# A change to a kernel

A Trainium2 kernel in raw Bass. Each change is traced through the code before it is run; then its result is given, and at the end why.

## The inputs

From the reference program:

~~~python
kernel_name = 'mk_adaln_d1_jaxref_r8_9aa6c8'
~~~

The reference program's inputs, by name, type and shape:

~~~text
L0_attn_u: float32 [4, 512, 256]
L0_attn_W_in: float32 [4640, 256]
L0_attn_conv_w: float32 [4352, 1, 4]
L0_attn_conv_b: float32 [4352]
L0_attn_z_bias: float32 [256]
L0_attn_D: float32 [32]
L0_attn_W_out: float32 [256, 256]
L0_ffn_W1: float32 [1024, 256]
L0_ffn_W2: float32 [256, 1024]
L0_ffn_W3: float32 [1024, 256]
L0_c: float32 [4, 256]
L0_wmod: float32 [256, 1536]
~~~

## The kernel

This version passes the check below. Parts that the changes do not touch are left out, as marked.

~~~python
from contextlib import ExitStack
import concourse.bass as bass
from concourse import mybir
F32 = mybir.dt.float32
F32R = mybir.dt.float32r
BF16 = mybir.dt.bfloat16
ALU = mybir.AluOpType
ACT = mybir.ActivationFunctionType
P = 128
B, L, D = 4, 512, 256
# ... lines 11 to 16 stand in the diff
JH = 4
NG = NH // JH
GT = 4
GC = JH * HD
NM = HID // P
BANK = 512
EPS = 1e-5
# ... lines 24 to 27 left out
def adaln_ssm_ffn_kernel(nc, u, w_bc, w_x, w_a, w_z, conv, d_rows, z_bias, w_out, w13, w2, c_t, wmod,
                         consts, out, sums_d, gates_d):
    with ExitStack() as ctx:
        def sb(name, shape, dt, where=ctx):
            return where.enter_context(nc.sbuf_tensor(name, shape, dt))
        def sem(name):
            return ctx.enter_context(nc.semaphore(name))
        ps = ctx.enter_context(nc.psum_tensor("ps", [P, 8, BANK], F32))
# ... lines 36 to 45 stand in the diff
        gates = sb("gates", [P, B, 2, D], F32)
        shift = sb("shift", [P, 2, KT, B], F32)
        scale1 = sb("scale1", [P, 2, KT, B], F32)
        stats = sb("stats", [P, CH, 6], F32)
        meanvar = sb("meanvar", [P, CH, 2], F32)
        vareps = sb("vareps", [P, CH], F32)
        rstd = sb("rstd", [P, CH], F32)
# ... lines 53 to 56 left out
        u_sb = sb("u_sb", [P, TT, D], F32, reg_a)
# ... lines 58 to 61 left out
        h32 = sb("h32", [P, 2, KT, L], F32, reg_a)
# ... lines 63 to 67 left out
        reg_b = ExitStack()
        sums = sb("sums", [P, JH, L], F32, reg_b)
        c_sb = sb("c_sb", [P, KT, B], F32, reg_b)
        c_exp = sb("c_exp", [P, KT, B], F32, reg_b)
        c_silu = sb("c_silu", [P, KT, B], F32, reg_b)
        p_tok = sb("p_tok", [P, TT, NH], F32, reg_b)
        e_tok = sb("e_tok", [P, TT, NH], F32, reg_b)
        dec = sb("dec", [P, NV, B, NH], F32, reg_b)
        conv_sb = sb("conv_sb", [P, NG * GT + 2, TAPS + 1], F32, reg_b)
        d_sb = sb("d_sb", [P, NH], F32, reg_b)
        wg_raw = sb("wg_raw", [P, GT, KT, P], F32, reg_b)
        wg_hi = sb("wg_hi", [P, GT, KT, P], F32R, reg_b)
        wg_lo = sb("wg_lo", [P, GT, KT, P], F32R, reg_b)
        cw_act = sb("cw_act", [P, GT, 2], F32, reg_b)
# ... lines 82 to 101 stand in the diff
        yv = sb("yv", [P, CH, D], F32)
        u2 = sb("u2", [P, CH, D], F32)
        sz = sb("sz", [P, KT, L], F32)
        gy = sb("gy", [P, KT, L], F32)
        hid_lo = sb("hid_lo", [P, NM, L], F32R)
        hid = sb("hid", [P, 2, L], F32)
        silu_sb = sb("silu_sb", [P, 2, L], F32)
        xn2 = sb("xn2", [P, CH, D], F32)
        h32b = sb("h32b", [P, KT, L], F32)
        h2_hi = sb("h2_hi", [P, KT, L], F32R)
        h2_lo = sb("h2_lo", [P, KT, L], F32R)
# ... lines 113 to 125 stand in the diff
        up_mm silu_done hid_done hhi2 hlo2 down_mm out_mul x2_done
        """.split()
        s = {n: sem(n) for n in names}
        block = ctx.enter_context(nc.Block())
        @block.sync
        def _(sp):
            def load(dst, src, name):
                sp.dma_start(dst, src).then_inc(s[name], 16)
            u_b = u.rearrange("(b c p) d -> b p c d", b=B, p=P)
            out_b = out.rearrange("(b c p) d -> b p c d", b=B, p=P)
            load(c_sb[:], c_t, "ld_c")
            load(u_sb[:, 0:CH, :], u_b[0], "ld_u0")
            load(cst[:], consts, "ld_cst")
            load(wmod_sb[:, :, 0:2 * D], wmod[:, :, 0:2 * D], "ld_wmod")
            load(wx_raw[:], w_x, "ld_wx")
            load(u_sb[:, CH:2 * CH, :], u_b[1], "ld_u1")
            load(wa_sb[:], w_a, "ld_wa")
            load(u_sb[:, 2 * CH:3 * CH, :], u_b[2], "ld_u2")
            load(conv_sb[:], conv, "ld_conv")
            load(u_sb[:, 3 * CH:, :], u_b[3], "ld_u3")
            load(wg_raw[:], w_bc[0], "ld_wg")
            load(wmod_sb[:, :, 2 * D:], wmod[:, :, 2 * D:], "ld_wmod2")
            load(d_sb[:], d_rows, "ld_d")
            load(wz_raw[:], w_z, "ld_wz")
            load(zb_sb[:], z_bias, "ld_zb")
            load(wo_sb[:], w_out, "ld_wo")
            load(stage[:], w13, "ld_w13")
            sp.wait_ge(s["sumsT_ev"], 1)
            for c in range(CH):
                sp.dma_start(sums_d.rearrange("(b h) (c l) -> c h b l", b=B, c=CH)[c],
                             sums_t[c * NH:(c + 1) * NH, :].rearrange("h (b l) -> h b l", b=B)).then_inc(s["st_sums"], 16)
            sp.wait_ge(s["st_sums"], 16 * CH)
            def load_sums(g, b, first=False):
                q = g * B + b
                for j in range(JH):
                    if not first:
# ... lines 162 to 170 stand in the diff
            sp.dma_start(gates_d, xn[0:B, 0, 0:2, :].rearrange("b k d -> b (k d)")).then_inc(s["st_gates"], 16)
            sp.wait_ge(s["st_gates"], 16)
            for b in range(B):
                sp.dma_start(gates[:, b].rearrange("p k d -> p (k d)"),
                             gates_d[b:b + 1, :].to_broadcast([P, 2 * D])).then_inc(s["ld_gates"], 16)
            for b in range(1, B):
                load_sums(0, b)
            with sp.Fori(1, NG - 1) as g:
# ... lines 179 to 182 left out
            for b in range(B):
                load_sums(NG - 1, b)
                if b == 0:
                    sp.wait_ge(s["w13_split"], NM)
                    load(stage[:, 0:NM * D], w2, "ld_w2")
            sp.wait_ge(s["xd_done"], NG * B)
            sp.wait_ge(s["proj"], NG * B * GT)
            for b in range(B):
                if b:
                    sp.wait_ge(s["x1_done"], 2 * b)
                load(u2[:], u_b[b], "ld_res")
            for b in range(B - 1):
                sp.wait_ge(s["x2_done"], SLOTS + CH * (b + 1))
                sp.dma_start(out_b[b], x_tok[:, b * CH:(b + 1) * CH, :]).then_inc(s["st_out"], 16)
            for c in range(CH):
                t = (B - 1) * CH + c
                sp.wait_ge(s["x2_done"], SLOTS + t + 1)
                sp.dma_start(out_b[B - 1][:, c, :], x_tok[:, t, :]).then_inc(s["st_out"], 16)
            sp.wait_ge(s["st_out"], 16 * (B - 1 + CH))
        @block.tensor
        def _(pe):
            mm = nc.tensor.matmul
# ... lines 205 to 252 left out
            def x_transposes(b):
                for xt in range(2):
                    n = 2 * b + xt
                    pe.wait_ge(s["xtaps"], 3 * (n + 1))
                    if n >= 2:
                        pe.wait_ge(s["xtok_ev"], n - 1)
# ... lines 259 to 262 left out
            def proj(g, b, t):
                n = (g * B + b) * GT + t
                if not (isinstance(g, int) and g == 0 and b == 0):
                    pe.wait_ge(s["taps"], (n - GT + 1) * 3)
                if b == 0:
                    pe.wait_ge(s["w_split"], (g * GT + t) * 2 + 2)
# ... lines 269 to 272 left out
                i.then_inc(s["proj"], 1)
            pe.wait_ge(s["ld_cst"], 16)
            norm_transposes(0)
            pe.wait_ge(s["ld_wmod"], 16)
# ... lines 277 to 279 left out
            pe.wait_ge(s["ld_wa"], 16)
# ... lines 281 to 289 left out
            proj(0, 0, 0)
            pe.wait_ge(s["ld_wmod2"], 16)
# ... lines 292 to 294 left out
            mm(ps[:, 7, :], triu, sp_a[:].rearrange("p b c h -> p (b c h)"), start=True,
               stop=True).then_inc(s["ptok_mm"], 1)
            pe.wait_ge(s["xtok_ev"], 2 * B)
            for c in range(CH - 1):
                for t in range(CH - 1 - c):
                    v = V0[c] + t
                    o = ps[:, 4 + v // 3, (v % 3) * B * NH:(v % 3 + 1) * B * NH]
                    i = mm(o, strict, sp_a[:, :, c, :], start=True, stop=(t == 0))
                    for k in range(t):
                        i = mm(o, ones, sp_a[:, :, c + 1 + k, :], start=False, stop=(k == t - 1))
            i.then_inc(s["dk_mm"], 1)
            def b_transposes(q, b, p, first):
                pe.wait_ge(s["taps"], 12 * q + 3 * (p + 1))
                if not first or p:
                    pe.wait_ge(s["bt_ev"], 2 * q + p)
                for c in range(CH - 1):
                    i = nc.tensor.transpose(ps[:, 6, c * P:(c + 1) * P],
                                            acc[:, b % 2, p, c * P:(c + 1) * P], ident)
                i.then_inc(s["bt"], 1)
            def scores(q, b, p, first):
                pe.wait_ge(s["taps"], 12 * q + 3 * (3 + p))
                if not first or p:
# ... lines 317 to 330 stand in the diff
                for p in range(2):
                    for c in range(CH - 1):
                        n = CH - 1 - c
                        o = ps[:, 6, 3 * P + p * 48 + c * 16:3 * P + (p + 1) * 48]
                        i = mm(o, b_tok[:, p, c * P:(c + 1) * P],
                               xds[:, b % 2, V0[c]:V0[c] + n, 16 * p:16 * (p + 1)],
                               start=(c == 0), stop=(c == CH - 2))
                i.then_inc(s["state"], 1)
            def inter(q, b, first):
                pe.wait_ge(s["st_copy"], 2 * q + 2)
                if not first:
                    pe.wait_ge(s["yoff_done"], q)
                    pe.wait_ge(s["y_mid"], q)
                for c in range(1, CH):
                    for p in range(2):
                        i = mm(ps[GC:2 * GC, 7, c * P:(c + 1) * P], st_sb[:, p, c - 1, :],
                               acc[:, b % 2, 2 + p, c * P:(c + 1) * P], start=(p == 0), stop=(p == 1))
                i.then_inc(s["inter"], 1)
# ... lines 349 to 359 stand in the diff
                pe.sem_inc(s["pe_waits"], 1)
                for c in range(CH):
                    rows = 2 * GC if c else GC
                    i = nc.tensor.transpose(ps[:, 7, c * 2 * GC:c * 2 * GC + rows],
                                            yt_sb[0:rows, c * P:(c + 1) * P], cst[0:rows, 0, 0:rows])
                i.then_inc(s["y_tok"], 1)
            def w2_transform(n):
                if n < 2:
                    pe.wait_ge(s["taps"], 3 * (NG * B * GT - GT + n + 1))
                else:
                    pe.wait_ge(s["mixed"], NG * B * JH)
                mm(ps[:, n, :], hadamard, stage[:, NM * D + n * BANK:NM * D + (n + 1) * BANK], start=True,
                   stop=True).then_inc(s["w2_mm"], 1)
            def z_project(b, zt):
                if not isinstance(b, int):
# ... lines 375 to 379 left out
                for kt in range(KT):
                    x0 = ht_hi[:, kt, bass.ds(b * L, L)]
                    x1 = ht_lo[:, kt, bass.ds(b * L, L)]
                    i = split_mm(ps[:, zt, :], wz_hi[:, zt, kt, :], wz_lo[:, zt, kt, :], x0, x1, kt == 0, kt == KT - 1)
                i.then_inc(s["z_mm"], 1)
            def step(g, b, gq=None, gr=None):
                bq, br = (b - 1) % B, (b - 2) % B
# ... lines 387 to 390 left out
                if not project:
                    pe.wait_ge(s["bfly"], 6)
                    pe.wait_ge(s["wz_split"], 2)
# ... lines 394 to 447 left out
            def yT_transposes(b, bank):
                if isinstance(b, int):
                    src = x_tok[:, b * CH:(b + 1) * CH, :]
                    pe.wait_ge(s["y_done"], (NG - 1) * B + b + 1)
                else:
                    src = yv
# ... lines 454 to 509 left out
            pe.wait_ge(s["taps"], NG * B * GT * 3)
# ... lines 511 to 514 left out
            pe.wait_ge(s["ld_wo"], 16)
# ... lines 516 to 528 left out
        def _(act):
            af = nc.scalar.activation
            act.wait_ge(s["ld_c"], 16)
            af(c_exp[:], c_sb[:], ACT.Exp, scale=-1.0).then_inc(s["c_exp_done"], 1)
            def h_parts(b):
                act.wait_ge(s["lnT_mm"], b + 1)
                for kt in range(KT):
# ... lines 536 to 539 left out
                    af(h32[:, b % 2, kt, :], ps[:, 2 + kt, :], ACT.Identity, bias=shift[:, 0, kt, b:b + 1],
                       scale=scale1[:, 0, kt, b:b + 1]).then_inc(s["h32_done"], 1)
                for kt in range(KT):
                    act.wait_ge(s["h32_done"], KT * b + kt + 1)
                    nc.scalar.copy(ht_hi[:, kt, b * L:(b + 1) * L], h32[:, b % 2, kt, :]).then_inc(s["hhi_done"], 1)
            def x_tap(b):
                for xt in range(2):
# ... lines 547 to 549 left out
                    af(acc[:, n // GT, n % GT, :], ps[:, xt, :], ACT.Identity, bias=w[:, TAPS:TAPS + 1],
                       scale=w[:, TAPS - 1:TAPS]).then_inc(s["xtap"], 1)
            def x_evacuate(b):
                for xt in range(2):
                    n = 2 * b + xt
                    act.wait_ge(s["xT_mm"], n + 1)
                    nc.scalar.copy(x_tok[:, b * CH:(b + 1) * CH, xt * P:(xt + 1) * P],
                                   ps[:, 4 + xt, :].rearrange("p (c m) -> p c m", c=CH)).then_inc(s["xtok_ev"], 1)
            act.wait_ge(s["mod_ev"], 2)
            act.wait_ge(s["ld_conv"], 16)
# ... lines 560 to 567 left out
            af(a_abs[:], ps[:, 6, :], ACT.Abs).then_inc(s["abs_done"], 1)
            act.wait_ge(s["abs_done"], 1)
            af(a_exp[:], a_abs[:], ACT.Exp, scale=-1.0).then_inc(s["aexp_done"], 1)
            act.wait_ge(s["aexp_done"], 1)
            af(a_exp[:], a_exp[:], ACT.Ln, bias=1.0).then_inc(s["aln_done"], 1)
            x_evacuate(B - 1)
            def last_tap(g, b, t):
                n = (g * B + b) * GT + t
                act.wait_ge(s["proj"], n + 1)
                af(acc[:, b % 2, t, :], ps[:, PROJ_BANK[t], :], ACT.Identity, bias=cw_act[:, t, 1:2],
                   scale=cw_act[:, t, 0:1]).then_inc(s["tap0"], 1)
            nc.scalar.copy(cw_act[:], conv_sb[:, 0:GT, TAPS - 1:TAPS + 1]).then_inc(s["cwa"], 1)
            act.wait_ge(s["xT_mm"], 2 * B)
            act.wait_ge(s["cwa"], 1)
            last_tap(0, 0, 0)
            act.wait_ge(s["p_copy"], 1)
            af(e_tok[:].rearrange("p t h -> p (t h)"), ps[:, 7, :], ACT.Exp, scale=-1.0).then_inc(s["e_done"], 1)
            act.wait_ge(s["dk_mm"], 1)
            for k in range(2):
                i = af(dec[:, 3 * k:3 * k + 3, :, :].rearrange("p v b h -> p (v b h)"), ps[:, 4 + k, 0:3 * B * NH],
                       ACT.Exp, scale=-1.0)
            i.then_inc(s["dec_done"], 1)
            act.wait_ge(s["sumsT_mm"], 1)
            nc.scalar.copy(sums_t[:], ps[:, 6, :]).then_inc(s["sumsT_ev"], 1)
# ... lines 592 to 607 stand in the diff
                    act.wait_ge(s["y_tok"], r)
                nc.scalar.copy(yt_sb[GC:2 * GC, P:], ps[GC:2 * GC, 7, P:]).then_inc(s["yt_ev"], 1)
            def intra_evacuate(r):
                act.wait_ge(s["intra"], r + 1)
                nc.scalar.copy(yt_sb[0:GC, :], ps[0:GC, 7, :]).then_inc(s["yt_ev"], 1)
            def w2_upper(n):
# ... lines 614 to 616 left out
            def step(g, b, attend=True, project=True, gq=None, gr=None, first=False):
                bq = (b - 1) % B
                q = gq * B + bq if attend else None
                first_r = isinstance(gr, int) and gr == 0 and b == 2
                if project and b == 0:
                    if attend:
                        act.wait_ge(s["tap0"], g * (GT * B))
# ... lines 624 to 655 stand in the diff
            last_tap(0, 0, 1)
            act.wait_ge(s["gate_mm"], 1)
            act.wait_ge(s["lnT_mm"], B)
# ... lines 659 to 664 stand in the diff
            with act.Fori(1, NG) as g:
                for b in range(B):
                    step(g, b, gq=(g - 1 if b == 0 else g), gr=(g - 1 if b < 2 else g))
            step(None, 0, gq=NG - 1, gr=NG - 1, project=False)
            def silu_gate(b):
                for zt in range(2):
                    act.wait_ge(s["z_mm"], 2 * b + zt + 1)
                    if not (isinstance(b, int) and b == 0):
                        act.wait_ge(s["gated"], KT * (b - 1) + zt + 1)
                    af(sz[:, zt, :], ps[:, zt, :], ACT.Silu, bias=zb_sb[:, zt:zt + 1]).then_inc(s["silu_z"], 1)
            def h2_parts(b):
                for kt in range(KT):
                    act.wait_ge(s["lnT2"], KT * b + kt + 1)
                    af(h32b[:, kt, :], ps[:, 6 + kt, :], ACT.Identity, bias=shift[:, 1, kt, bass.ds(b, 1)],
                       scale=scale1[:, 1, kt, bass.ds(b, 1)]).then_inc(s["h32b_done"], 1)
# ... lines 680 to 682 left out
            def hidden(b):
                for m in range(NM):
                    n = b * NM + m
                    act.wait_ge(s["up_mm"], n + 1)
                    af(silu_sb[:, m % 2, :], ps[:, m % 2, :], ACT.Silu).then_inc(s["silu_done"], 1)
                    act.wait_ge(s["hid_done"], n + 1)
                    nc.scalar.copy(hid_hi[:, m, :], hid[:, m % 2, :]).then_inc(s["hhi2"], 1)
            act.wait_ge(s["ld_zb"], 16)
# ... lines 691 to 705 left out
        def _(dve):
            ts = nc.vector.tensor_scalar
            tt = nc.vector.tensor_tensor
# ... lines 709 to 714 left out
            tt(c_silu[:], c_sb[:], c_exp[:], ALU.mult).then_inc(s["c_silu_done"], 1)
            dve.wait_ge(s["c_silu_done"], 1)
            def statistics(src, n, names):
                st, ag, ep, rs, done = names
                for c in range(CH):
                    nc.vector.bn_stats(stats[:, c, :], src[:, c, :]).then_inc(s[st], 1)
                for c in range(CH):
                    dve.wait_ge(s[st], n * CH + c + 1)
                    dve.sem_inc(s["dve_waits"], 1)
# ... lines 724 to 726 left out
            def normalise(src, dst, n, names):
                st, ag, ep, rs, done = names
                dve.wait_ge(s[rs], n + 1)
                for c in range(CH):
                    ts(dst[:, c, :], src[:, c, :], meanvar[:, c, 0:1], rstd[:, c:c + 1], ALU.subtract,
                       ALU.mult).then_inc(s[done], 1)
# ... lines 733 to 741 left out
            def taps(a, bank, w, name, n, between=()):
# ... lines 743 to 760 left out
            def gate_rows():
                size, sign = (xn[0:B, i, 0:2, :].rearrange("b k d -> b (k d)") for i in range(2))
                dve.wait_ge(s["gate_abs"], 1)
                ts(sign, ps[0:B, 2, :], 0.0, 2.0, ALU.is_ge, ALU.mult).then_inc(s["gate_sign"], 1)
                ts(size, size, 0.25, None, ALU.max).then_inc(s["gate_sign"], 1)
                dve.wait_ge(s["gate_sign"], 2)
                stt(size, sign, -1.0, size, ALU.add, ALU.mult).then_inc(s["gate_ev"], 1)
            statistics1(0)
            normalise1(0)
            dve.wait_ge(s["ld_wx"], 16)
            nc.vector.tensor_copy(wx_hi[:], wx_raw[:]).then_inc(s["wx_split"], 1)
            dve.wait_ge(s["wx_split"], 1)
            tt(wx_lo[:], wx_raw[:], wx_hi[:].bitcast(F32), ALU.subtract).then_inc(s["wx_split"], 1)
# ... lines 774 to 779 left out
            dve.wait_ge(s["ld_conv"], 16)
            x_taps(0)
            normalise1(3)
            for b in range(1, B):
                x_taps(b)
            dve.wait_ge(s["aln_done"], 1)
            stt(sp_a[:].rearrange("p b c h -> p (b c h)"), ps[:, 6, :], 0.0, a_exp[:], ALU.max,
                ALU.add).then_inc(s["sp_done"], 1)
            modulation(1)
# ... lines 789 to 804 stand in the diff
                    src = ps[NS * a:NS * (a + 1), 6, 3 * P:3 * P + 96].rearrange("n (p t w) -> n p t w", p=2, t=3)
                    for p in range(2):
                        k = 2 * HD * p + HD * a
                        i = nc.vector.tensor_copy(st_sb[NS * a:NS * (a + 1), p, :, k:k + HD],
                                                  src[:, p, :, HD * a:HD * (a + 1)])
                    i.then_inc(s["st_copy"], 1)
            def y_combine(gq, q, b):
                x = x_tok[:, b * CH:(b + 1) * CH, bass.ds(gq * GC, GC)]
                x_later = x_tok[:, b * CH + 1:(b + 1) * CH, bass.ds(gq * GC, GC)]
                y = ps[:, 7, 0:2 * P].rearrange("p (c k w) -> p c k w", c=CH, k=2)
                def from_earlier():
                    dve.wait_ge(s["y_tok"], q + 1)
                    e = e_tok[:, b * CH + 1:(b + 1) * CH, bass.ds(gq * JH, JH)]
                    tt(y_off[:].rearrange("p c (j e) -> p c j e", j=JH),
                       y[:, 1:, 1].rearrange("p c (j e) -> p c j e", j=JH),
                       e.unsqueeze(3).to_broadcast([P, 3, JH, HD]), ALU.mult).then_inc(s["yoff_done"], 1)
                def inside():
                    dve.wait_ge(s["xd_done"], q + 1)
                    tt(x, y[:, :, 0], x, ALU.add).then_inc(s["y_mid"], 1)
                def total():
                    dve.wait_ge(s["yoff_done"], q + 1)
                    dve.wait_ge(s["y_mid"], q + 1)
                    tt(x_later, x_later, y_off[:], ALU.add).then_inc(s["y_done"], 1)
                return from_earlier, inside, total
            def w2_lower(n):
# ... lines 830 to 832 left out
                tt(w, ps[:, n, :], h.bitcast(F32), ALU.subtract).then_inc(s["w2_split"], 1)
            def step(g, b, attend=True, project=True, gq=None, gr=None, first=False):
                bq = (b - 1) % B
                q = gq * B + bq if attend else None
                if project and b == 0:
                    if attend:
                        dve.wait_ge(s["taps"], g * (3 * GT * B))
                    nc.vector.tensor_copy(cw_dve[:], conv_sb[:, bass.ds(g * GT, GT), 0:3]).then_inc(s["cwd"], 1)
                if project:
                    if b == 0:
# ... lines 843 to 850 stand in the diff
                else:
                    w2_lower(0)
                    for y_step in y_steps:
# ... lines 854 to 869 stand in the diff
                step(0, b, gq=0, gr=(None if b == 1 else 0), first=(b == 1))
            with dve.Fori(1, NG) as g:
                for b in range(B):
                    step(g, b, gq=(g - 1 if b == 0 else g), gr=(g - 1 if b < 2 else g))
            step(None, 0, gq=NG - 1, gr=NG - 1, project=False)
            def gate(b):
                for kt in range(KT):
                    dve.wait_ge(s["yT_mm"], KT * b + kt + 1)
                    dve.wait_ge(s["silu_z"], KT * b + kt + 1)
                    if not (isinstance(b, int) and b == 0):
                        dve.wait_ge(s["oproj"], 2 * b)
                    bank = 4 if isinstance(b, int) and b == 0 else 2
                    tt(gy[:, kt, :], ps[:, bank + kt, :], sz[:, kt, :], ALU.mult).then_inc(s["gated"], 1)
            def residual1(b):
                dve.wait_ge(s["ld_gates"], 16 * B)
                dve.wait_ge(s["ld_res"], (b + 1) * 16)
                ga = gates[:, bass.ds(b, 1), 0, :].to_broadcast([P, 2, D])
                bank = 4 if isinstance(b, int) and b == 0 else 2
                for h in range(2):
# ... lines 889 to 891 left out
                    if not (isinstance(b, int) and b == 0):
                        dve.wait_ge(s["x1_done"], n - 1)
                    tt(ga_out[:, h], o, ga, ALU.mult).then_inc(s["res_mul"], 1)
# ... lines 895 to 899 left out
            def statistics2(b):
                dve.wait_ge(s["ld_c"], 16)
# ... lines 902 to 912 left out
            def hidden(b):
                for m in range(NM):
# ... lines 915 to 917 left out
                    tt(hid[:, m % 2, :], ps[:, 2 + m % 2, :], silu_sb[:, m % 2, :], ALU.mult).then_inc(s["hid_done"], 1)
# ... lines 919 to 921 left out
            def hidden_low(n, m):
                dve.wait_ge(s["hhi2"], n + 1)
                tt(hid_lo[:, m, :], hid[:, m % 2, :], hid_hi[:, m, :].bitcast(F32), ALU.subtract).then_inc(s["hlo2"], 1)
            def residual2(b, c):
# ... lines 926 to 930 left out
                tt(t, ps[:, 4 + c % 2, 0:D].unsqueeze(1), gates[:, bass.ds(b, 1), 1, :], ALU.mult).then_inc(s["out_mul"], 1)
                dve.wait_ge(s["out_mul"], SLOTS + n + 1)
                tt(x, x, t, ALU.add).then_inc(s["x2_done"], 1)
# ... lines 934 to 947 left out
            for name in ("hlo2", "out_mul", "x2_done"):
                dve.sem_inc(s[name], SLOTS)
# ... lines 950 to 967 left out
        def _(pool):
            gp = nc.gpsimd
            def await_unit(name, value):
                pool.wait_ge(s[name], value)
                pool.sem_inc(s["pool_waits"], 1)
            gp.memset(minus_half[:], -0.5).then_inc(s["half_set"], 1)
            gp.memset(rstd[:], 1.0).then_inc(s["half_set"], 1)
            pool.wait_ge(s["half_set"], 2)
# ... lines 976 to 981 stand in the diff
                gp.tensor_copy(wg_hi[:, t], wg_raw[:, t]).then_inc(s["w_split"], 1)
                await_unit("w_split", n + 1)
                gp.tensor_tensor(wg_lo[:, t], wg_raw[:, t], wg_hi[:, t].bitcast(F32), ALU.subtract).then_inc(s["w_split"], 1)
            def inverse_root(n, eps_name, name):
                await_unit(eps_name, n + 1)
                gp.tensor_tensor(rstd[:], vareps[:], minus_half[:], ALU.pow).then_inc(s[name], 1)
            def h_low(b):
                for kt in range(KT):
                    pool.wait_ge(s["hhi_done"], KT * b + kt + 1)
                    gp.tensor_tensor(ht_lo[:, kt, b * L:(b + 1) * L], h32[:, b % 2, kt, :],
                                     ht_hi[:, kt, b * L:(b + 1) * L].bitcast(F32), ALU.subtract).then_inc(s["hlo_done"], 1)
# ... lines 993 to 997 left out
            pool.wait_ge(s["ld_wg"], 16)
            for t in range(GT):
                split_tile(0, t)
            pool.wait_ge(s["ld_wz"], 16)
            gp.tensor_copy(wz_hi[:], wz_raw[:]).then_inc(s["wz_split"], 1)
            pool.wait_ge(s["wz_split"], 1)
            gp.tensor_tensor(wz_lo[:], wz_raw[:], wz_hi[:].bitcast(F32), ALU.subtract).then_inc(s["wz_split"], 1)
            pool.wait_ge(s["ld_d"], 16)
            def scale_x(gq, q, b, first, second):
                if not first:
                    await_unit("state", q)
                for c in range(CH - 1):
                    n = CH - 1 - c
                    xc = x_tok[:, b * CH + c:b * CH + c + 1, bass.ds(gq * GC, GC)]
                    x4 = xc.rearrange("p t (j e) -> p t j e", j=JH).to_broadcast([P, n, JH, HD])
                    d4 = dec[:, V0[c]:V0[c] + n, b, bass.ds(gq * JH, JH)].unsqueeze(3).to_broadcast([P, n, JH, HD])
                    o4 = xds[:, b % 2, V0[c]:V0[c] + n, :].rearrange("p t (j e) -> p t j e", j=JH)
                    gp.tensor_tensor(o4, x4, d4, ALU.mult).then_inc(s["xds_done"], 1)
                if not (first or second):
                    await_unit("intra", q - 1)
                x = x_tok[:, b * CH:(b + 1) * CH, bass.ds(gq * GC, GC)]
# ... lines 1019 to 1034 stand in the diff
                scale_x(gq, q, bq, first, isinstance(q, int) and q == 1)
                for j in range(JH):
                    mask(q, j)
                    if j == 1 and ffn_tile is not None:
                        split_ffn(ffn_tile)
                    if split and j % 2:
                        if j == 1:
                            await_unit("ld_wg", (g + 2) * 16)
                        for t in range(j - 1, j + 1):
                            await_unit("proj", (g * B + B - 1) * GT + t + 1)
# ... lines 1045 to 1050 stand in the diff
                if isinstance(m, int):
                    pool.wait_ge(s["ld_w13"], 16)
                    pool.wait_ge(s["xp_mm"], 2 * B)
                    pool.wait_ge(s["hlo_done"], KT * B)
                    pool.wait_ge(s["a_mm"], B)
                    pool.wait_ge(s["st_gates"], 16)
                hi, lo, raw = (w[:, bass.ds(m, 1)] for w in (w13_hi, w13_lo, w13r))
                gp.tensor_copy(hi, raw).then_inc(s["w13_hi_done"], 1)
                await_unit("w13_hi_done", m + 1)
                gp.tensor_tensor(lo, raw, hi.bitcast(F32), ALU.subtract).then_inc(s["w13_split"], 1)
# ... lines 1061 to 1065 left out
            half = [stage[:, 0:NM * D], stage[:, NM * D:]]
            def butterfly(k):
                w = 1 << k
                src = half[k % 2].rearrange("p (n e w d) -> p n e (w d)", e=2, w=w, d=D)
                dst = half[1 - k % 2].rearrange("p (n e w d) -> p n e (w d)", e=2, w=w, d=D)
                if k:
                    pool.wait_ge(s["bfly"], 2 * k)
                gp.tensor_tensor(dst[:, :, 0], src[:, :, 0], src[:, :, 1], ALU.add).then_inc(s["bfly"], 1)
                gp.tensor_tensor(dst[:, :, 1], src[:, :, 0], src[:, :, 1], ALU.subtract).then_inc(s["bfly"], 1)
# ... lines 1075 to 1081 left out
            def y_values(b):
                gp.tensor_copy(yv[:], x_tok[:, bass.ds(b * CH, CH), :]).then_inc(s["yv_done"], 1)
            inverse_root(0, "eps2", "rs2")
            inverse_root(1, "eps2", "rs2")
            with pool.Fori(2, B) as b:
                await_unit("yT_mm", KT * b)
                y_values(b)
                inverse_root(b, "eps2", "rs2")
def _layout(i):
    import numpy as np
    f = {k: np.asarray(v) for k, v in i.items()}
    w_in = f["L0_attn_W_in"]
    conv_w = f["L0_attn_conv_w"][:, 0, :]
    nb = NH * NS
# ... lines 1096 to 1098 left out
    bt = tiles(w_in[D:D + nb]).reshape(P, NG, 2, KT, P)
    ct = tiles(w_in[D + nb:D + 2 * nb]).reshape(P, NG, 2, KT, P)
    taps = np.concatenate([conv_w, f["L0_attn_conv_b"][:, None]], axis=1)
    xc = taps[:D].reshape(2, P, TAPS + 1)
    bc = taps[D:D + nb].reshape(NG, 2, P, TAPS + 1)
    cc = taps[D + nb:].reshape(NG, 2, P, TAPS + 1)
    groups = np.concatenate([bc, cc], axis=1).reshape(NG * GT, P, TAPS + 1)
    w1, w3 = (tiles(f[n]) for n in ("L0_ffn_W1", "L0_ffn_W3"))
    n = np.arange(P)
    had = np.array([[1.0]])
# ... lines 1109 to 1115 stand in the diff
        "w_x": tiles(w_in[:D]),
        "w_a": k_major(w_in[2 * D + 2 * nb:]),
        "w_z": tiles(w_in[D + 2 * nb:2 * D + 2 * nb]),
        "conv": np.concatenate([groups, xc], axis=0).transpose(1, 0, 2),
        "d_rows": np.broadcast_to(f["L0_attn_D"], (P, NH)),
        "z_bias": f["L0_attn_z_bias"].reshape(2, P).T,
        "w_out": k_major(f["L0_attn_W_out"]),
        "w13": np.stack([w1, w3], axis=2).reshape(P, -1),
# ... lines 1124 to 1128 left out
def kernel(**inputs):
# ... lines 1130 to 1139 left out
    args.append(nc.dram_tensor("out_0", (B * L, D), _mybir.dt.float32, kind="ExternalOutput").ap())
    args.append(nc.dram_tensor("running_sums", (B * NH, L), _mybir.dt.float32).ap())
    args.append(nc.dram_tensor("gate_rows", (B, 2 * D), _mybir.dt.float32).ap())
# ... lines 1143 to 1145 left out
~~~

## The check

Each version is built for the chip and then run in the instruction-level simulator with its race detector on. The run must end, and the outputs must be finite and agree with the reference within bounds. A version can fail by a data race, a semaphore race, a deadlock, NaN or inf, wrong values, a read of memory that it has not written, or a refusal by the build. The simulator fills memory that was never written with NaN and refuses most reads of bytes that still belong to an earlier tile. The race detector takes semaphore waits and drains, with what follows from them, as order. Queue order serves between TensorE's matmuls and transposes, except in the row-tile case below; on another engine it does not order a compute instruction's write after an earlier compute instruction's read, whatever the distance. It also counts as data races, when nothing orders them, two engines on one PSUM bank and 32-partition quadrant, reads included; two matmuls from different row tiles of one tiling mode into one bank and quadrant; and two Pool instructions in which different Q7 cores both read or both write the same 16 partitions, the cores being counted from each operand's start partition. A wait on an engine's compute instruction covers its earlier compute instructions. Most reads of SBUF or PSUM bytes last written under another tensor's name are refused, padding included.

## Change 1, to the kernel above

~~~diff
--- before.py
+++ after.py
@@ -11,6 +11,7 @@
 NH, HD, NS = 32, 8, 64
 HID = 1024
 TAPS = 4
+HP = P // 2
 KT = D // P
 CH = L // P
 TT = B * CH
@@ -36,10 +37,10 @@
         ht_hi = sb("ht_hi", [P, KT, B * L], F32R)
         ht_lo = sb("ht_lo", [P, KT, B * L], F32R)
         x_tok = sb("x_tok", [P, TT, D], F32)
-        cst = sb("cst", [P, 5, P], F32)
+        cst = sb("cst", [P, 6, P], F32)
         ident, triu, strict, ones, hadamard = (cst[:, i, :] for i in range(5))
+        tri_e = cst[:, 5, 0:HP]
         wo_sb = sb("wo_sb", [P, KT, D], F32)
-        wz_raw = sb("wz_raw", [P, 2, KT, P], F32)
         wz_hi = sb("wz_hi", [P, 2, KT, P], F32R)
         wz_lo = sb("wz_lo", [P, 2, KT, P], F32R)
         zb_sb = sb("zb_sb", [P, 2], F32)
@@ -82,20 +83,28 @@
         cw_dve = sb("cw_dve", [P, GT, 3], F32, reg_b)
         p_slot = sb("p_slot", [P, TT, JH], F32, reg_b)
         acc = sb("acc", [P, 2, GT, L], F32, reg_b)
-        decay = sb("decay", [P, JH, L], F32, reg_b)
+        decay_l = sb("decay_l", [P, 2, 2, CH, HP], F32, reg_b)
+        decay_e = sb("decay_e", [P, 2, CH, HP], F32, reg_b)
         reg_c = ExitStack()
         a_abs = sb("a_abs", [P, TT * NH], F32, reg_c)
         a_exp = sb("a_exp", [P, TT * NH], F32, reg_c)
         sums_t = sb("sums_t", [P, L], F32, reg_c)
         wa_sb = sb("wa_sb", [P, KT, NH], F32, reg_c)
         sp_a = sb("sp_a", [P, B, CH, NH], F32, reg_c)
+        wz_raw = sb("wz_raw", [P, 2, KT, P], F32, reg_c)
         reg_c.close()
-        mix = sb("mix", [P, JH, L], F32, reg_b)
+        mix_l = sb("mix_l", [P, 2, 2, CH, HP], F32, reg_b)
+        mix_e = sb("mix_e", [P, 2, CH, HP], F32, reg_b)
         b_tok = sb("b_tok", [P, 2, 3 * P], F32, reg_b)
         yt_sb = sb("yt_sb", [2 * GC, L], F32, reg_b)
         xds = sb("xds", [P, 2, NV, GC], F32, reg_b)
         st_sb = sb("st_sb", [P, 2, 3, GC], F32, reg_b)
         xs = sb("xs", [P, 2, JH * (P + HD)], F32, reg_b)
+        xe = sb("xe", [P, 2, 2, CH, GC], F32, reg_b)
+        b_diag = sb("b_diag", [P, 2, CH, P], F32, reg_b)
+        sums_e = sb("sums_e", [P, 2, CH, HP], F32, reg_b)
+        p_up = sb("p_up", [P, TT, NH], F32, reg_b)
+        pe_slot = sb("pe_slot", [P, TT, 2], F32, reg_b)
         y_off = sb("y_off", [P, 3, GC], F32, reg_b)
         reg_b.close()
         hid_hi = sb("hid_hi", [P, NM, L], F32R)
@@ -113,13 +122,13 @@
         ga_out = stage[:, 0:4 * D].rearrange("p (n c d) -> p n c d", n=2, c=2)
         gb_out = stage[:, 4 * D:6 * D].rearrange("p (n c d) -> p n c d", n=2, c=1)
         names = """
-        ld_c ld_wmod ld_wmod2 ld_u0 ld_u1 ld_u2 ld_u3 ld_cst ld_wx ld_wa ld_conv ld_sum0 ld_sum1 ld_sum2 ld_sum3 st_sums ld_d ld_wg ld_wz ld_zb ld_wo
+        ld_c ld_wmod ld_wmod2 ld_u0 ld_u1 ld_u2 ld_u3 ld_cst ld_wx ld_wa ld_conv ld_sum0 ld_sum1 ld_sum2 ld_sum3 ld_sume0 ld_sume1 ld_pup ld_xe xe_done xe_zero bd_zero bd_done diffe_done st_sums ld_d ld_wg ld_wz ld_zb ld_wo
         ld_w13 ld_w2 ld_res st_out
         c_exp_done c_one c_rec c_silu_done mod_mm mod_ev gate_mm gate_abs gate_sign gate_ev st_gates ld_gates
         bnst bnag eps1 rs half_set xn_done lnT_mm h32_done hhi_done hlo_done wx_split wz_split
         xp_mm xtap xtaps xT_mm xtok_ev a_mm abs_done aexp_done aln_done sp_done ptok_mm dk_mm
         e_done dec_done p_copy sumsT_mm sumsT_ev st_zero
-        wraw_free w_split cwa cwd p_sl pool_waits dve_waits pe_waits proj tap0 taps bt bt_ev diff_done exp_done score mixed state st_copy masked
+        wraw_free w_split cwa cwd p_sl pool_waits dve_waits pe_waits sp_waits proj tap0 taps bt bt_ev diff_done exp_done score mixed state st_copy masked
         xds_done xs_done xd_done inter intra yt_ev y_tok xs_zero yoff_done y_mid y_done
         w13_hi_done w13_split bfly w2_mm w2_hi_done w2_split
         yv_done z_mm yT_mm silu_z gated oproj res_mul x1_done bn2 ag2 eps2 rs2 xn2_done lnT2 h32b_done h2hi_done h2lo_done
@@ -162,9 +171,31 @@
                         sp.wait_ge(s["diff_done"], 4 * q + j - 3)
                     row = sums_d[bass.ds(b * NH + g * JH + j, 1), :]
                     sp.dma_start(sums[:, j, :], row.to_broadcast([P, L])).then_inc(s[f"ld_sum{j}"], 16)
+                    if j % 2:
+                        p = j // 2
+                        if not first:
+                            sp.wait_ge(s["diffe_done"], 2 * q + p - 1)
+                            sp.sem_inc(s["sp_waits"], 1)
+                        for a in range(2):
+                            row = sums_d[bass.ds(b * NH + g * JH + 2 * p + a, 1), :]
+                            early = row.rearrange("a (c l) -> a c l", c=CH)[:, :, 0:HP].to_broadcast([HP, CH, HP])
+                            sp.dma_start(sums_e[HP * a:HP * (a + 1), p], early).then_inc(s[f"ld_sume{p}"], 16)
+                if not (isinstance(q, int) and q < 1):
+                    sp.wait_ge(s["xd_done"], q)
+                    sp.sem_inc(s["sp_waits"], 1)
+                if not (isinstance(q, int) and q < 2):
+                    sp.wait_ge(s["intra"], q - 1)
+                    sp.sem_inc(s["sp_waits"], 1)
+                for p in range(2):
+                    k = 2 * HD * p + HD
+                    sp.dma_start(xe[HP:P, b % 2, p, :, k:k + HD],
+                                 x_tok[0:HP, b * CH:(b + 1) * CH, bass.ds(g * GC + k, HD)]).then_inc(s["ld_xe"], 16)
             def load_group(g):
                 sp.wait_ge(s["w_split"], g * (2 * GT))
                 sp.dma_start(wg_raw[:], w_bc[bass.ds(g, 1)].rearrange("a p t k m -> p (a t) k m")).then_inc(s["ld_wg"], 16)
+            sp.dma_start(p_up[HP:P], p_tok[0:HP]).then_inc(s["ld_pup"], 16)
+            sp.wait_ge(s["xtok_ev"], 2 * B)
+            sp.wait_ge(s["xe_zero"], 1)
             load_sums(0, 0, first=True)
             load_group(1)
             sp.wait_ge(s["gate_ev"], 1)
@@ -317,14 +348,18 @@
                     pe.wait_ge(s["mixed"], 4 * q + 2 * p)
                 else:
                     pe.wait_ge(s["gate_ev"], 1)
+                pe.wait_ge(s["bd_done"], 4 * q + 2 * p + 2)
                 for c in range(CH):
+                    early, late = slice(c * P, c * P + HP), slice(c * P + HP, (c + 1) * P)
                     for a in range(2):
-                        i = mm(ps[:, 2 + a, c * P:(c + 1) * P],
+                        i = mm(ps[:, 2 + a, c * HP:(c + 1) * HP],
                                acc[NS * a:NS * (a + 1), b % 2, p, c * P:(c + 1) * P],
-                               acc[NS * a:NS * (a + 1), b % 2, 2 + p, c * P:(c + 1) * P],
-                               start=True, stop=True)
-                        if c == CH - 1:
-                            i.then_inc(s["score"], 1)
+                               acc[NS * a:NS * (a + 1), b % 2, 2 + p, late], start=True, stop=True)
+                    if c == CH - 1:
+                        i.then_inc(s["score"], 1)
+                    i = mm(ps[:, 2, (CH + c) * HP:(CH + c + 1) * HP], b_diag[:, p, c, :], acc[:, b % 2, 2 + p, early],
+                           start=True, stop=True)
+                i.then_inc(s["score"], 1)
             def states(q, b):
                 pe.wait_ge(s["bt_ev"], 2 * q + 2)
                 pe.wait_ge(s["xds_done"], 3 * q + 3)
@@ -349,11 +384,16 @@
             def intra(q, b):
                 pe.wait_ge(s["xs_done"], q + 1)
                 pe.wait_ge(s["mixed"], 4 * q + 4)
+                pe.wait_ge(s["xe_done"], 2 * q + 2)
+                pe.wait_ge(s["xd_done"], q + 1)
                 for c in range(CH):
+                    for p in range(2):
+                        mm(ps[0:GC, 7, c * P:c * P + HP], xe[:, b % 2, p, c, :], mix_e[:, p, c, :],
+                           start=(p == 0), stop=(p == 1))
                     for j in range(JH):
                         k = j * P + c * GC
-                        i = mm(ps[0:GC, 7, c * P:(c + 1) * P], xs[:, b % 2, k:k + GC],
-                               mix[:, j, c * P:(c + 1) * P], start=(j == 0), stop=(j == JH - 1))
+                        i = mm(ps[0:GC, 7, c * P + HP:(c + 1) * P], xs[:, b % 2, k:k + GC],
+                               mix_l[:, j // 2, j % 2, c, :], start=(j == 0), stop=(j == JH - 1))
                 i.then_inc(s["intra"], 1)
             def y_transposes(q):
                 pe.wait_ge(s["yt_ev"], 2 * q + 2)
@@ -592,16 +632,25 @@
             def b_evacuate(q, p):
                 act.wait_ge(s["bt"], 2 * q + p + 1)
                 nc.scalar.copy(b_tok[:, p, :], ps[:, 6, 0:3 * P]).then_inc(s["bt_ev"], 1)
-            def decays(q, b, j, first):
-                act.wait_ge(s[f"ld_sum{j}"], 16 * (q + 1))
+            def decays(q, b, p, first):
                 if not first:
-                    act.wait_ge(s["mixed"], 4 * q + j - 3)
+                    act.wait_ge(s["mixed"], 4 * q + 2 * p - 2)
+                for a in range(2):
+                    j = 2 * p + a
+                    act.wait_ge(s[f"ld_sum{j}"], 16 * (q + 1))
+                    for c in range(CH):
+                        i = af(decay_l[:, p, a, c, :], sums[:, j, c * P + HP:(c + 1) * P], ACT.Relu,
+                               bias=p_slot[:, b * CH + c, j:j + 1])
+                    i.then_inc(s["diff_done"], 1)
+                act.wait_ge(s[f"ld_sume{p}"], 32 * (q + 1))
                 for c in range(CH):
-                    i = af(decay[:, j, c * P:(c + 1) * P], sums[:, j, c * P:(c + 1) * P], ACT.Relu,
-                           bias=p_slot[:, b * CH + c, j:j + 1])
-                i.then_inc(s["diff_done"], 1)
-                act.wait_ge(s["diff_done"], 4 * q + j + 1)
-                af(decay[:, j, :], decay[:, j, :], ACT.Exp, scale=-1.0).then_inc(s["exp_done"], 1)
+                    i = af(decay_e[:, p, c, :], sums_e[:, p, c, :], ACT.Relu,
+                           bias=pe_slot[:, b * CH + c, p:p + 1])
+                i.then_inc(s["diffe_done"], 1)
+                act.wait_ge(s["diff_done"], 4 * q + 2 * p + 2)
+                af(decay_l[:, p], decay_l[:, p], ACT.Exp, scale=-1.0).then_inc(s["exp_done"], 1)
+                act.wait_ge(s["diffe_done"], 2 * q + p + 1)
+                af(decay_e[:, p], decay_e[:, p], ACT.Exp, scale=-1.0).then_inc(s["exp_done"], 1)
             def inter_evacuate(r, start):
                 act.wait_ge(s["inter"], r + 1)
                 if not start:
@@ -624,32 +673,35 @@
                     nc.scalar.copy(cw_act[:], conv_sb[:, bass.ds(g * GT, GT), TAPS - 1:TAPS + 1]).then_inc(s["cwa"], 1)
                 if project and b == 1:
                     act.wait_ge(s["exp_done"], g * 4 * B) if not (isinstance(g, int) and g == 0) else None
-                    nc.scalar.mul(p_slot[:], p_tok[:, :, bass.ds(g * JH, JH)], -1.0).then_inc(s["p_sl"], 1)
-                    act.wait_ge(s["p_sl"], g + 1)
+                    pg = bass.ds(g * JH, JH)
+                    nc.scalar.mul(p_slot[:], p_tok[:, :, pg], -1.0).then_inc(s["p_sl"], 1)
+                    for a, src in enumerate((p_tok, p_up)):
+                        half = slice(HP * a, HP * (a + 1))
+                        v = src[half, :, pg].rearrange("s t (p a) -> s t p a", a=2)[:, :, :, a]
+                        nc.scalar.mul(pe_slot[half], v, -1.0).then_inc(s["p_sl"], 1)
+                    act.wait_ge(s["p_sl"], 3 * g + 3)
                 if attend:
                     b_evacuate(q, 0)
-                    decays(q, bq, 0, first)
                 if gr is not None:
                     inter_evacuate(gr * B + (b - 2) % B, first_r)
+                if attend:
+                    decays(q, bq, 0, first)
                 if project:
                     if b == 0:
                         act.wait_ge(s["cwa"], g + 1)
                     last_tap(g, b, 0)
                 else:
                     w2_upper(0)
-                if attend:
-                    decays(q, bq, 1, first)
                 if gr is not None:
                     intra_evacuate(gr * B + (b - 2) % B)
                 if attend:
-                    decays(q, bq, 2, first)
                     b_evacuate(q, 1)
                 if project:
                     last_tap(g, b, 1)
                 else:
                     w2_upper(1)
                 if attend:
-                    decays(q, bq, 3, first)
+                    decays(q, bq, 1, first)
                 if project:
                     last_tap(g, b, 2)
                     last_tap(g, b, 3)
@@ -659,6 +711,8 @@
             af(xn[0:B, 0, 0:2, :].rearrange("b k d -> b (k d)"), ps[0:B, 2, :], ACT.Abs).then_inc(s["gate_abs"], 1)
             last_tap(0, 0, 2)
             last_tap(0, 0, 3)
+            act.wait_ge(s["ld_pup"], 16)
+            act.wait_ge(s["wz_split"], 2)
             act.wait_ge(s["st_sums"], 16 * CH)
             for b in range(1, B):
                 step(0, b, gq=0, gr=(None if b == 1 else 0), first=(b == 1))
@@ -789,16 +843,27 @@
             nc.vector.tensor_copy(cw_dve[:], conv_sb[:, 0:GT, 0:3]).then_inc(s["cwd"], 1)
             dve.wait_ge(s["ptok_mm"], 1)
             nc.vector.tensor_copy(p_tok[:].rearrange("p t h -> p (t h)"), ps[:, 7, :]).then_inc(s["p_copy"], 1)
-            def mix_head(q, j, first):
-                dve.wait_ge(s["score"], 4 * q + j + 1)
-                dve.wait_ge(s["masked"], 4 * q + j + 1)
+            def mix_pair(q, p, first):
                 if not first:
                     dve.wait_ge(s["intra"], q)
-                tt(mix[:, j, :], ps[:, 2 + j % 2, :], decay[:, j, :], ALU.mult).then_inc(s["mixed"], 1)
+                dve.wait_ge(s["score"], 4 * q + 2 * p + 2)
+                dve.wait_ge(s["masked"], 4 * q + 2 * p + 1)
+                tt(mix_l[:, p].rearrange("s a c l -> s a (c l)"), ps[:, 2:4, 0:CH * HP],
+                   decay_l[:, p].rearrange("s a c l -> s a (c l)"), ALU.mult).then_inc(s["mixed"], 1)
+                dve.wait_ge(s["masked"], 4 * q + 2 * p + 2)
+                tt(mix_e[:, p].rearrange("s c l -> s (c l)"), ps[:, 2, CH * HP:],
+                   decay_e[:, p].rearrange("s c l -> s (c l)"), ALU.mult).then_inc(s["mixed"], 1)
             def conv_tile(g, b, t, between=()):
                 n = (g * B + b) * GT + t
                 dve.wait_ge(s["tap0"], n + 1)
                 taps(acc[:, b % 2, t, :], PROJ_BANK[t], cw_dve[:, t, :], "taps", 3 * n, between)
+            def diagonal(g, b, p):
+                u = g * B + b
+                dve.wait_ge(s["taps"], 12 * u + 3 * (p + 1))
+                for a in range(2):
+                    half = slice(NS * a, NS * (a + 1))
+                    src = acc[half, b % 2, p, :].rearrange("n (c l) -> n c l", c=CH)[:, :, 0:HP]
+                    nc.vector.tensor_copy(b_diag[half, p, :, HP * a:HP * (a + 1)], src).then_inc(s["bd_done"], 1)
             def copy_states(q, first):
                 dve.wait_ge(s["state"], q + 1)
                 for a in range(2):
@@ -843,8 +908,7 @@
                         dve.wait_ge(s["cwd"], g + 1)
                     conv_tile(g, b, 0)
                 if attend:
-                    mix_head(q, 0, first)
-                    mix_head(q, 1, first)
+                    mix_pair(q, 0, first)
                 y_steps = y_combine(gr, gr * B + (b - 2) % B, (b - 2) % B) if gr is not None else ()
                 if project:
                     conv_tile(g, b, 1, y_steps)
@@ -854,16 +918,20 @@
                         y_step()
                     w2_lower(1)
                 if attend:
-                    mix_head(q, 2, first)
-                    mix_head(q, 3, first)
+                    mix_pair(q, 1, first)
                     copy_states(q, first)
                 if project:
+                    diagonal(g, b, 0)
+                    diagonal(g, b, 1)
                     conv_tile(g, b, 2)
                     conv_tile(g, b, 3)
             dve.wait_ge(s["cwd"], 1)
             conv_tile(0, 0, 0)
             conv_tile(0, 0, 1)
             gate_rows()
+            dve.wait_ge(s["bd_zero"], 1)
+            diagonal(0, 0, 0)
+            diagonal(0, 0, 1)
             conv_tile(0, 0, 2)
             conv_tile(0, 0, 3)
             for b in range(1, B):
@@ -976,6 +1044,8 @@
             gp.tensor_tensor(rstd[:], rstd[:], minus_half[:], ALU.pow).then_inc(s["half_set"], 1)
             gp.memset(st_sb[:], 0.0).then_inc(s["st_zero"], 1)
             gp.memset(xs[:], 0.0).then_inc(s["xs_zero"], 1)
+            gp.memset(xe[:], 0.0).then_inc(s["xe_zero"], 1)
+            gp.memset(b_diag[:], 0.0).then_inc(s["bd_zero"], 1)
             pool.wait_ge(s["half_set"], 3)
             def split_tile(g, t):
                 n = (g * GT + t) * 2
@@ -1019,16 +1089,27 @@
                 own = xs[:, b % 2].rearrange("p (j n) -> p j n", j=JH)[:, :, 0:P]
                 own = own.rearrange("p j (c w) -> p c j w", c=CH)[:, :, :, 0:HD]
                 gp.tensor_copy(own, x.rearrange("p c (j e) -> p c j e", j=JH)).then_inc(s["xs_done"], 1)
+                for p in range(2):
+                    k = 2 * HD * p
+                    gp.tensor_copy(xe[0:HP, b % 2, p, :, k:k + HD],
+                                   x_tok[0:HP, b * CH:(b + 1) * CH, bass.ds(gq * GC + k, HD)]).then_inc(s["xe_done"], 1)
+                await_unit("ld_xe", 32 * (q + 1))
+                await_unit("xe_done", 2 * q + 2)
                 await_unit("xs_done", q + 1)
                 await_unit("xds_done", 3 * q + 3)
                 x4 = x.rearrange("p c (j e) -> p c j e", j=JH)
                 d4 = d_sb[:, bass.ds(gq * JH, JH)].unsqueeze(1).unsqueeze(3).to_broadcast([P, CH, JH, HD])
                 gp.tensor_tensor(x4, x4, d4, ALU.mult).then_inc(s["xd_done"], 1)
             def mask(q, j):
+                p = j // 2
                 await_unit("exp_done", 4 * q + j + 1)
-                v = decay[:, j, :].rearrange("p (c l) -> p c l", c=CH)
-                gp.affine_select(out=v, in_=v, compare_op=ALU.is_ge, fill=0.0, base=0, pattern=[[0, CH], [1, P]],
-                                 channel_multiplier=-1).then_inc(s["masked"], 1)
+                if j % 2 == 0:
+                    v = decay_l[:, p].rearrange("s a c l -> s (a c) l")
+                    gp.affine_select(out=v, in_=v, compare_op=ALU.is_ge, fill=0.0, base=HP, pattern=[[0, 2 * CH], [1, HP]],
+                                     channel_multiplier=-1).then_inc(s["masked"], 1)
+                else:
+                    v = decay_e[:, p]
+                    gp.tensor_tensor(v, v, tri_e.unsqueeze(1).to_broadcast([P, CH, HP]), ALU.mult).then_inc(s["masked"], 1)
             def step(g, b, gq, first=False, split=False, ffn_tile=None):
                 bq = (b - 1) % B
                 q = gq * B + bq
@@ -1045,6 +1126,8 @@
                             split_tile(g + 1, t)
             pool.wait_ge(s["dec_done"], 1)
             pool.wait_ge(s["xs_zero"], 1)
+            pool.wait_ge(s["xe_zero"], 1)
+            pool.wait_ge(s["bd_zero"], 1)
             pool.wait_ge(s["xtok_ev"], 2 * B)
             w13r = stage[:].rearrange("p (m h k n) -> p m h k n", m=NM, h=2, k=KT)
             def split_ffn(m):
@@ -1109,7 +1192,7 @@
     while len(had) < P:
         had = np.block([[had, had], [had, -had]])
     consts = np.stack([np.eye(P), n[:, None] <= n[None, :], n[:, None] > n[None, :], np.ones((P, P)),
-                       had / np.sqrt(HID)], axis=1).astype(np.float32)
+                       had / np.sqrt(HID), n[:, None] % HP <= n[None, :] % HP], axis=1).astype(np.float32)
     return {
         "u": f["L0_attn_u"].reshape(B * L, D),
         "w_bc": np.concatenate([bt, ct], axis=2).transpose(1, 0, 2, 3, 4),
~~~

### Trace

1. Hunks in order.
- `HP = 64`; `cst` gains a sixth plane `tri_e`; `wz_raw` leaves the long-lived space for `reg_c`.
- `decay`/`mix` become `decay_l`, `decay_e`, `mix_l`, `mix_e`. New: `xe`, `b_diag`, `sums_e`, `p_up`, `pe_slot`. New semaphores too.
- SP: loads of `sums_e`, `xe`, `p_up`, with waits on `diffe_done`, `xd_done`, `intra`.
- PE `scores`: late halves in banks 2 and 3, early halves in bank 2 columns 256..511. `intra`: extra `xe` group in bank 7.
- ACT: `decays` per pair, `pe_slot`, reordered step, waits on `ld_pup` and `wz_split`.
- DVE: `mix_pair`, `diagonal`. Pool: two memsets, `xe` copies, new `mask`. Host: sixth constant.

2. Does the arithmetic hold? For early targets, `b_diag[half, p, :, HP*a:HP*(a+1)]` makes a block-diagonal stationary operand, K=128. Output row 64a+l is head a's B at position l against C at targets 0..63. Late targets keep all 128 sources. The late mask computes 64 + l − p ≥ 0, which is right; `tri_e` is n%64 ≤ col%64, right for stacked heads. `xe` puts head 2p at column 16p on rows 0..63 and head 2p+1 at 16p+8 on rows 64..127, zeros elsewhere. `pe_slot` takes head 2p from `p_tok[0:64]` and head 2p+1 from `p_up[64:128]`, a copy of `p_tok[0:64]`. The values agree.

3. Bank 2 gets 64-row tiles for a=0 and a K=128 matmul; bank 3 gets only a=1. Two row tiles of one mode never share a bank. Each score matmul is a complete `start=True, stop=True` group, and the Trainium skill (PSUM) says `first_mm` clears bits, not data, so finished columns stay. In `intra`, the early group stops before the late group starts in the same quadrant. Bank 7 closes the same way.

4. Counts. `score` rises by 2 per pair: q=0 gives 2, 4; q=5 gives 22, 24, matching `4 * q + 2 * p + 2`. `mixed`, `masked` and `exp_done` rise by 4 per unit. `decays` waits for `mixed` 4q+2p−2, exactly the second increment of `mix_pair(q-1, p)`. `diffe_done` for reuse of `sums_e` is 2(q−1)+p+1 = 2q+p−1, as written. The last unit q=31 needs `mixed` 128, which 32 units produce.

5. `p_slot` is rewritten at b=1 after `exp_done` reaches 16g. That covers unit 4g−1, the last user of the old group; `p_sl` then grows by three, matching `3 * g + 3`.

6. Can `ld_xe` or `ld_sume` be met by increments of a different load? `ld_xe` for q+1 is issued only after `sp.wait_ge(s["xd_done"], q)` with q replaced by q+1. Pool increments that only after `await_unit("ld_xe", 32 * (q + 1))`. `sums_e` loads wait for `diffe_done`, which follows ACT's wait for 32(q+1). Each threshold needs every earlier increment. No semaphore race.

7. `xe` hazards. Slot q%2 was read by `intra(q-2)`; SP waits for `intra` q−1, and Pool has the same wait unless first or second. The DMA reads `x_tok` before Pool scales it, because Pool awaits `ld_xe`; the added copies are awaited through `xe_done`. PE waits for `xd_done` q+1, so the DMA half has landed. Zeros: SP and Pool wait for `xe_zero`.

8. `b_diag` hazards. `diagonal(g, b, p)` overwrites after `mix_pair(q, 1)`, which waited for `score` 4q+4, so the preceding unit's reads are done. `taps` 12u+3(p+1) covers its source; `bd_done` 4q+2p+2 covers PE's read. Zeros are ordered by DVE's `bd_zero` wait. The closing step has no project, and unit 31 was prepared in step (7,3).

9. Is `p_up` ordered after `p_copy`? SP has already waited for `sumsT_ev`, and ACT evacuates it after `sumsT_mm`. The PE lines that read `p_tok` are left out; the dataflow places them after `p_copy`. For `tri_e`, Pool follows `exp_done`, downstream of PE's `ld_cst` wait.

10. Pool engines and cores: the `xe` copies use partition 0 for both operands; masks are full-width. No PSUM operand is on Pool. `mix_pair` has one PSUM and one SBUF tensor. Partition starts are 0 or 64, and dim 0 carries the partitions in the DMAs.

11. Deadlock by the reordered ACT step? `inter_evacuate` now precedes `decays(q, bq, 0)`. In the former order only head 0 had been produced before it, and no PE wait uses `mixed` 4q+1, so PE's `inter` cannot need it. `intra_evacuate` still follows the pair that yields `mixed` 4q+2. On SP, `load_sums(q)` waits for `xd_done` of unit q−1 and `intra` of unit q−2, both older than the units fed. In the loop, `load_group` waits for splits that Pool runs after a `scale_x`, masks and `proj` waits, all of earlier units. No cycle.

12. Aliasing. In `reg_c`, `wz_raw` spans bytes 8448..10496, under `b_tok` (6144..9216) and `yt_sb` (9216..11264). Both are written by ACT only after `wz_split` 2. `mix_e` overlies `sums_t`, whose stores precede the loads that feed `mixed`. Every word of `mix_l` and `mix_e` read is written under that name. After `reg_b`, `u2` sits over `wg_hi`/`wg_lo` as before, since offsets through `acc` are unchanged. `xn2` now also covers `b_tok` and `yt_sb`; its DVE write follows `oproj` on PE. The tail order is partly left out.

13. Space, with NV=6 from the two `dec` banks: `reg_b` reaches about 80128 bytes (formerly 73856). With `wz_raw` removed and `cst` grown, the peak rises about 4736 bytes. Printed long-lived tensors sum to about 66.9 KB and `stage` is 16384. `reg_a` holds `u_sb` 16384 and `h32` 8192 plus omitted tensors. If `wmod_sb`, three `wx` tiles and `xn` all live there and all of it still lay under `reg_b`, it is 51200 and the sum is about 214.6 KB against about 212,800. If what lies there under `reg_b` is 49152, the sum is about 212.6 KB and fits. The deciding declarations are left out, so the total cannot be formed; this remains a real risk.

14. Weighing: values, counts, lifetimes and cycles close. The riskiest new access is the DMA of `x_tok` into `xe`, closed by `await_unit("ld_xe", 32 * (q + 1))`. The only open fault is a refusal for SBUF space, which rests on unprinted lines. The forecast is a pass, with refusal as the main alternative.

Verdict before the run: it passes the check (chance of passing: 69 in 100).

### Result

The version passed the check.

## Why change 1 passed

A near version failed with a data race:

~~~text
RaceCondition: Single-core race (core 0)
WRITE(b_tok) without proper synchronization with prior op READ(wz_raw) which is Pool instruction #34, but this WRITE is only synchronized with Pool instructions through #32.
Prior Instruction I-5094 :  PL TensorTensor wait:S[wz_split]>=1 out=[dt.float32r@wz_lo_set:[[512, 128], [1, 512]]] in=[dt.float32@wz_raw_set:[[512, 128], [1, 512]], dt.float32@wz_hi_set:[[512, 128], [1, 512]]] op=AluOpType.subtract  update:S[wz_split]++1
Current Instruction I-2898 : ACT TensorCopy wait:S[bt]>=2 out=[dt.float32@b_tok_set+384:[[768, 128], [1, 384]]] in=[dt.float32@ps_set+3072:[[4096, 128], [1, 384]]]  update:S[bt_ev]++1
~~~

From that version to this one:

~~~diff
--- before.py
+++ after.py
@@ -129,5 +129,5 @@
         xp_mm xtap xtaps xT_mm xtok_ev a_mm abs_done aexp_done aln_done sp_done ptok_mm dk_mm
         e_done dec_done p_copy sumsT_mm sumsT_ev st_zero
-        wraw_free w_split cwa cwd p_sl pool_waits dve_waits pe_waits proj tap0 taps bt bt_ev diff_done exp_done score mixed state st_copy masked
+        wraw_free w_split cwa cwd p_sl pool_waits dve_waits pe_waits sp_waits proj tap0 taps bt bt_ev diff_done exp_done score mixed state st_copy masked
         xds_done xs_done xd_done inter intra yt_ev y_tok xs_zero yoff_done y_mid y_done
         w13_hi_done w13_split bfly w2_mm w2_hi_done w2_split
@@ -176,10 +176,15 @@
                         if not first:
                             sp.wait_ge(s["diffe_done"], 2 * q + p - 1)
+                            sp.sem_inc(s["sp_waits"], 1)
                         for a in range(2):
                             row = sums_d[bass.ds(b * NH + g * JH + 2 * p + a, 1), :]
                             early = row.rearrange("a (c l) -> a c l", c=CH)[:, :, 0:HP].to_broadcast([HP, CH, HP])
                             sp.dma_start(sums_e[HP * a:HP * (a + 1), p], early).then_inc(s[f"ld_sume{p}"], 16)
+                if not (isinstance(q, int) and q < 1):
+                    sp.wait_ge(s["xd_done"], q)
+                    sp.sem_inc(s["sp_waits"], 1)
                 if not (isinstance(q, int) and q < 2):
                     sp.wait_ge(s["intra"], q - 1)
+                    sp.sem_inc(s["sp_waits"], 1)
                 for p in range(2):
                     k = 2 * HD * p + HD
@@ -381,5 +386,5 @@
                 pe.wait_ge(s["mixed"], 4 * q + 4)
                 pe.wait_ge(s["xe_done"], 2 * q + 2)
-                pe.wait_ge(s["ld_xe"], 32 * (q + 1))
+                pe.wait_ge(s["xd_done"], q + 1)
                 for c in range(CH):
                     for p in range(2):
@@ -708,4 +713,5 @@
             last_tap(0, 0, 3)
             act.wait_ge(s["ld_pup"], 16)
+            act.wait_ge(s["wz_split"], 2)
             act.wait_ge(s["st_sums"], 16 * CH)
             for b in range(1, B):
~~~

The change moves `wz_raw` from its own long-lived space into `reg_c`, whose bytes are handed on after `reg_c.close()`. Counted from the region's start, `wz_raw` takes 8448..10496. The tensors opened next put `b_tok` at 6144..9216 and `yt_sb` at 9216..11264. ACT writes both, and without a wait Pool may still be reading `wz_raw` in the subtract that makes `wz_lo`.

The second half, `b_tok[:, 1, :]`, takes 7680..9216 and shares 768 bytes with `wz_raw`; the first half ends at 7680 and shares none. The message fits: I-2898 is the ACT copy with `S[bt]>=2` into `b_tok_set+384`, and I-5094 is Pool's subtract reading `wz_raw`. The write was ordered only through Pool instruction #32; the read is #34.

The passing version adds `act.wait_ge(s["wz_split"], 2)` before ACT's first `step`. That subtract makes the second increment, so every later ACT write to `b_tok` or `yt_sb` follows it, and also the earlier Pool copy that reads `wz_raw`. Before the change `wz_raw` shared no bytes with them.

The deciding rule, that a write over reused bytes needs waits or drains, with what follows from them, that cover another engine's earlier read, comes from the check's race detector and the message.

On a chip. No chip run of this version is shown, and a pass in the simulator leaves that open.

The trace in hindsight. The forecast was right. Step 12 decided the case: its offsets 8448..10496, 6144..9216 and 9216..11264 recount correctly, and it closes the overlap with `wz_split` 2, the wait that orders the near version's racing pair. Step 14 ranked the `xe` DMA riskiest, while the near version's message named the overlay.

Step 13 could not form the space total, step 9 placed PE's reads of `p_tok` by dataflow, and step 12's tail order was partly left out. The pass settles all three for this build and simulator only.

To carry over. When a tensor moves into a region whose bytes are reused, compute which later tensors cover it, and check that each write of them is ordered, by waits or drains with what follows from them, after all reads and writes of the moved tensor, on every engine.
